# A change to a kernel

A Trainium2 kernel in raw Bass. Each change is traced through the code before it is run; then its result is given, and at the end why.

## The inputs

From the reference program:

~~~python
kernel_name = 'mk_sandwich_d1_jaxref_r2_701821'
_drawn_inputs = setup_inputs
def setup_inputs(seed: int=0):
    np.random.seed(seed)
    _w = jnp.asarray
    def _L0_attn_setup():
        import jax, jax.numpy as jnp
        import numpy as np
        B, S, H, NH = (8, 2048, 512, 16)
        HD = H // NH
        EPS_ATTN = 1e-06
        EPS_LN = 1e-12
        key = jax.random.key(seed)
        ks = jax.random.split(key, 10)
        s = 1.0 / np.sqrt(H)
        return {'input_tensor': jax.random.normal(ks[0], (B, S, H), dtype=jnp.float32), 'attention_mask': jnp.zeros((B, S), dtype=jnp.int32), 'Wq': jax.random.normal(ks[1], (H, H), dtype=jnp.float32) * s, 'bq': jnp.zeros((H,), dtype=jnp.float32), 'Wk': jax.random.normal(ks[2], (H, H), dtype=jnp.float32) * s, 'bk': jnp.zeros((H,), dtype=jnp.float32), 'Wv': jax.random.normal(ks[3], (H, H), dtype=jnp.float32) * s, 'bv': jnp.zeros((H,), dtype=jnp.float32), 'Wd': jax.random.normal(ks[4], (H, H), dtype=jnp.float32) * s, 'bd': jnp.zeros((H,), dtype=jnp.float32), 'gamma': jnp.ones((H,), dtype=jnp.float32), 'beta': jnp.zeros((H,), dtype=jnp.float32)}
    _L0_attn_in = _L0_attn_setup()
    def _L0_ffn_setup():
        import jax, jax.numpy as jnp
        import numpy as np
        B, N, D = (4, 1024, 512)
        SPARSITY = 0.01
        key = jax.random.key(seed)
        k1, k2, k3 = jax.random.split(key, 3)
        x = jax.random.normal(k1, (B, N, D), dtype=jnp.float32)
        spatial = jax.random.normal(k2, (D, D), dtype=jnp.float32) * 0.02
        freq = jnp.fft.fft(spatial, axis=-1)
        k = int(D * SPARSITY)
        mag = jnp.abs(freq)
        kth = jax.lax.top_k(mag, k)[0][:, -1:]
        w_sparse = jnp.where(mag >= kth, freq, 0.0 + 0j)
        bias = jax.random.normal(k3, (D,), dtype=jnp.float32) * 0.01
        return {'x': x, 'w_freq_real': jnp.real(w_sparse).astype(jnp.float32), 'w_freq_imag': jnp.imag(w_sparse).astype(jnp.float32), 'bias': bias}
    _L0_ffn_in = _L0_ffn_setup()
    _d = {'L0_attn_input_tensor': _L0_attn_in['input_tensor'], 'L0_attn_attention_mask': _L0_attn_in['attention_mask'], 'L0_attn_Wq': _L0_attn_in['Wq'], 'L0_attn_bq': _L0_attn_in['bq'], 'L0_attn_Wk': _L0_attn_in['Wk'], 'L0_attn_bk': _L0_attn_in['bk'], 'L0_attn_Wv': _L0_attn_in['Wv'], 'L0_attn_bv': _L0_attn_in['bv'], 'L0_attn_Wd': _L0_attn_in['Wd'], 'L0_attn_bd': _L0_attn_in['bd'], 'L0_attn_gamma': _L0_attn_in['gamma'], 'L0_attn_beta': _L0_attn_in['beta'], 'L0_ffn_w_freq_real': _L0_ffn_in['w_freq_real'], 'L0_ffn_w_freq_imag': _L0_ffn_in['w_freq_imag'], 'L0_ffn_bias': _L0_ffn_in['bias']}
    _x0 = _d['L0_attn_input_tensor']
    _d['L0_attn_input_tensor'] = jax.random.normal(jax.random.fold_in(jax.random.key(seed), 1), (8, 2048, 512), dtype=_x0.dtype)
    del _x0
    return _d
def setup_inputs(seed=0):
    import zlib
    import numpy as np
    out = dict(_drawn_inputs(seed))
    spreads = {'L0_attn_bq': (0.0, 2.0),
     'L0_attn_bk': (0.0, 2.0),
     'L0_attn_bv': (0.0, 0.1),
     'L0_attn_bd': (0.0, 0.1),
     'L0_attn_gamma': (1.0, 0.2),
     'L0_attn_beta': (0.0, 0.1)}
    factors = {'L0_attn_Wq': 8.0, 'L0_attn_Wk': 8.0, 'L0_attn_Wv': 4.908, 'L0_ffn_bias': 21.837}
    for name, (base, spread) in spreads.items():
        noise = np.random.default_rng([zlib.crc32(name.encode()), seed]).standard_normal(out[name].shape)
        drawn = base * np.exp(spread * noise) if base else spread * noise
        out[name] = jnp.asarray(drawn.astype(out[name].dtype))
    for name, factor in factors.items():
        out[name] = (out[name] * factor).astype(out[name].dtype)
    return out
~~~

## The kernel

This version passes the check below. Parts that the changes do not touch are left out, as marked.

~~~python
from contextlib import ExitStack
import concourse.bass as bass
from concourse import mybir
P = 128
TPG = 4
F32 = mybir.dt.float32
F32R = mybir.dt.float32r
I32 = mybir.dt.int32
U32 = mybir.dt.uint32
ALU = mybir.AluOpType
ACT = mybir.ActivationFunctionType
EPS_LN = 1e-5
EPS_INNER = 1e-12
EPS_ATTN = 1e-6
RSQRT_MAGIC = 1597463007
NEWTON = 3
def ticks(i, c):
    return c * 4 + (i - 3)
def two_back(i, c):
    return c * 4 - 4 if i < 2 else c * 4 + (i - 5)
def steps(b, i, c):
    return c * 4 + (i - 3) + b * 3
def back(i, c, n):
    return (i - n, c) if i >= n else (i - n + TPG, c - 1)
def wait(eng, sem, count):
    if isinstance(count, int) and count <= 0:
        return
    eng.wait_ge(sem, count + 1)
# ... lines 29 to 31 left out
def build(nc, x, wq, wk, wv, wd, bq, bk, bv, bd, gamma, beta, wr, wi, fbias, dft, consts, spread_f, out):
    ROWS, D = x.shape
    C = D // P
    B = 8
    NG = ROWS // (B * P * TPG)
    NH = 16
    GR = TPG * P
    assert C == 4 and NG == 4 and D == 512 and GR == 512
    with ExitStack() as ctx:
        def sb(name, shape, dt=F32):
            return ctx.enter_context(nc.sbuf_tensor(name, shape, dt))
        def sem(name):
            return ctx.enter_context(nc.semaphore(name))
        def sems(name):
            return [sem(f"{name}{i}") for i in range(TPG)]
        q_T = sb("q_T", [P, C, NG * GR])
        w_qT = sb("w_qT", [P, 2, C, D], F32R)
# ... lines 49 to 51 left out
        w_dT = sb("w_dT", [P, C, D])
        kvw = sb("kvw", [P, 2, C, D], F32R)
        act_T = sb("act_T", [P, 2, C, GR], F32R)
# ... lines 55 to 61 left out
        kv_T = sb("kv_T", [P, C, P])
# ... lines 63 to 75 left out
        bq1_col = sb("bq1_col", [P, C])
        nbq_col = sb("nbq_col", [P, C])
# ... lines 78 to 98 left out
        k1, e_k, k_f, e_q = (work[:, 2 * j:2 * j + 2, :] for j in range(4))
# ... lines 100 to 107 left out
        banks = [ctx.enter_context(nc.psum_tensor(f"bank{i}", [P, D], F32)) for i in range(8)]
        kx_ps = banks[0:4]
        hs_ps = banks[0:2]
        den_ps, zrow_ps = banks[2], banks[3]
        zb_ps = [banks[3], banks[2]]
        mm_ps = banks[4:6]
        t_ps = banks[6:8]
        def setup_sems(names):
            return [sem(n) for n in names.split()]
# ... lines 117 to 129 left out
        xthi, rq_ok, eq_ok, rk_ok, ek_ok, khi_ok, x1hi_ok, kx_act, kvwhi, den_ok, zhi_ok, qhi_ok = by_act[:12]
# ... lines 131 to 133 left out
        ln1_ok, xtlo, q_ok, k1_ok, k_ok, klo_ok, ksum_ok, kx_dve, kv_ok, kvwlo, z_ok, zlo_ok, qp_ok, r1g_ok, h_ok = by_dve[:15]
        bn_ok, mv_ok, (rs_ok, nm_ok, rsy_ok, x3lo, fin_ok), x2_ok = by_dve[15:18], by_dve[18:21], by_dve[21:26], by_dve[26:]
        by_pe = made_by("q_ps kx_done ksum_ps kv_ps kvw_ps d_ps dt_ps zt_ps zb_done hs_done x3t_ps y_ps") + sems("x1t_ps") + sems("k_ps")
        q_ps, kx_done, ksum_ps, kv_ps, kvw_ps, d_ps, dt_ps, zt_ps, zb_done, hs_done, x3t_ps, y_ps = by_pe[:12]
# ... lines 138 to 144 left out
        def _(sp):
            start(sp, by_sp)
            def load_xa(i, c, first_row):
                wait(sp, x1f_ok[i], c - 1)
                sp.dma_start(xa[:, i, :], x[bass.ds(first_row + i * P, P), :]).then_inc(xa_in[i], 16)
            def load_xb(i, c, first_row):
                wait(sp, x2_ok[i], c - 1)
                sp.dma_start(xb[:, i, :], x[bass.ds(first_row + i * P, P), :]).then_inc(xb_in[i], 16)
# ... lines 153 to 170 left out
            sp.dma_start(x1f[:, 0, :], fbias.partition_broadcast(P)).then_inc(w_in3, 16)
            sp.dma_start(x1f[:, 1, :], bd.partition_broadcast(P)).then_inc(w_in3, 16)
            sp.wait_ge(setup_done, 1)
            def batch(b, last):
                row = b * (NG * GR)
                for i in range(TPG):
                    load_xb(i, b * NG + 1, row)
                for g in range(NG):
                    wrapped = last and g == NG - 1
                    for i in range(TPG):
                        load_xa(i, b * NG + (g + 2), 0 if wrapped else row + (g + 1) * GR)
                for k in range(NG * TPG + TPG):
                    g, i = divmod(k, TPG)
                    if k >= TPG:
                        store(i, b * NG + g, row + (g - 1) * GR)
                    if g + 1 < NG:
                        load_xb(i, b * NG + (g + 2), row + (g + 1) * GR)
# ... lines 188 to 246 left out
        def _(act):
            start(act, by_act)
            def copy(dst, src):
                return act.activation(dst, src, ACT.Copy)
            def make_x1f(i, c):
                wait(act, ln1_ok, c)
                wait(act, x1t_ps[i], c - 1)
                wait(act, x1lo_ok[i], c - 1)
                act.activation(x1f[:, i, :], xa[:, i, :], ACT.Identity, bias=nm1[:, i:i + 1], scale=r1[:, i:i + 1]).then_inc(x1f_ok[i], 1)
            def xt_hi(i, c):
                wait(act, x1t_ps[i], c)
                wait(act, k_ps[i], c - 1)
                copy(act_T[:, 0, :, i * P:(i + 1) * P], t_ps[i % 2][:].rearrange("p (c n) -> p c n", c=C)).then_inc(xthi, 1)
            def exp_q(u, c):
                wait(act, q_ps, ticks(u, c))
                wait(act, q_ok, two_back(u, c))
                act.activation(e_q[:, u % 2, :], mm_ps[u % 2][:], ACT.Relu, bias=nbq_col[:, u:u + 1], scale=-1.0).then_inc(rq_ok, 1)
                wait(act, rq_ok, ticks(u, c))
                act.activation(e_q[:, u % 2, :], e_q[:, u % 2, :], ACT.Exp, scale=-1.0).then_inc(eq_ok, 1)
            def split_x1(i, c, b):
                wait(act, kx_done, c * 4 - 4)
                wait(act, y_ps, b * (NG * TPG))
                wait(act, x1f_ok[i], c)
                copy(x1_hi[i], x1f[:, i, :]).then_inc(x1hi_ok, 1)
# ... lines 271 to 280 left out
            def copy_den(c):
                wait(act, d_ps, c)
                wait(act, dt_ps, c - 1)
                copy(den_sb, den_ps[0:NH, :]).then_inc(den_ok, 1)
            def z_hi(c):
                wait(act, zt_ps, c)
                wait(act, zb_done, c * 4 - 4)
                copy(z_hl[:, 0, :], den_ps[0:NH, :]).then_inc(zhi_ok, 1)
            def q_hi(i, c, g, before):
                wait(act, qp_ok, c * 4)
                wait(act, hs_done, before)
                copy(act_T[:, 0, :, i * P:(i + 1) * P], q_T[:, :, bass.ds(g * GR + i * P, P)]).then_inc(qhi_ok, 1)
            def root(j, i, c):
                wait(act, mv_ok[j], ticks(i, c))
                eps = 0 if j else 1
                act.activation(sd[:, j:j + 1], mv[:, j, 1:2], ACT.Sqrt, bias=eps_col[:, eps:eps + 1]).then_inc(sd_ok[j], 1)
            def normalise(j, dst, src, done):
                act.activation(dst, src, ACT.Identity, bias=nm[:, j:j + 1], scale=rs[:, j:j + 1]).then_inc(done, 1)
            def make_n(i):
                normalise(0, h[:, i % 2, :], h[:, i % 2, :], n_ok)
            def make_u(i):
                normalise(1, h[:, i % 2, :], h[:, i % 2, :], u_ok)
            def make_x3(i, c):
                wait(act, x3t_ps, two_back(i, c))
                normalise(2, x3[:, i % 2, :], x2[:, i, :], x3_ok)
            def x3_hi(i, c):
                wait(act, x3t_ps, ticks(i, c))
                wait(act, y_ps, two_back(i, c))
                copy(x3_T[:, i % 2, 0, :, :], t_ps[i % 2][:].rearrange("p (c n) -> p c n", c=C)).then_inc(x3hi, 1)
            def y_root(i, c):
                wait(act, y_ps, ticks(i, c))
                act.activation(junk, mm_ps[i % 2][:], ACT.Square, accum_out=ssq[:, i % 2:i % 2 + 1]).then_inc(ysq_ok, 1)
                wait(act, ysq_ok, ticks(i, c))
                act.activation(sd_y[:, i % 2:i % 2 + 1], ssq[:, i % 2:i % 2 + 1], ACT.Sqrt, bias=eps_col[:, 0:1], scale=1.0 / D).then_inc(sdy_ok, 1)
# ... lines 315 to 326 left out
                make_x1f(i, 1)
            for i in range(TPG):
                xt_hi(i, 1)
            def phase1(c, b, more):
                exp_q(0, c)
                exp_q(1, c)
                split_x1(0, c, b)
                split_x1(1, c, b)
                exp_q(2, c)
                split_x1(2, c, b)
                split_x1(3, c, b)
                exp_q(3, c)
                make_x1f(0, c + 1)
                make_x1f(1, c + 1)
                for i in range(TPG):
                    exp_k(i, c)
                    if i < 2:
                        make_x1f(i + 2, c + 1)
                    if more:
                        xt_hi(i, c + 1)
                    split_k(i, c)
            def slot(i, c, b, prev, coming=None, den=None):
                one, two, three, four = (back(i, c, n) if prev or i >= n else None for n in (1, 2, 3, 4))
                if coming is not None:
                    q_hi(*coming)
                if den is not None:
                    copy_den(den)
                if two:
                    root(2, *two)
                if three:
                    x3_hi(*three)
                root(0, i, c)
                if one:
                    root(1, *one)
                wait(act, nm_ok, steps(b, i, c))
                make_n(i)
                if four:
                    y_root(*four)
                if one:
                    make_u(one[0])
                if two:
                    make_x3(*two)
            def phase2(c, b, g, prev, more):
                done = c * 4 - 4
                slot(0, c, b, prev, (1, c, g, done), c + 1 if more else None)
                if more:
                    z_hi(c + 1)
                slot(1, c, b, prev, (2, c, g, done))
                slot(2, c, b, prev, (3, c, g, done))
                slot(3, c, b, prev, (0, c + 1, g + 1, c * 4 - 3) if more else None)
            def phase2_end(c, b):
                root(2, 2, c)
                x3_hi(1, c)
                wait(act, nm_ok, steps(b, 0, c + 1))
                make_x3(2, c)
                y_root(0, c)
                x3_hi(2, c)
                y_root(1, c)
                root(1, 3, c)
                wait(act, nm_ok, steps(b, 1, c + 1))
                make_u(3)
                xt_hi(0, c + 1)
                xt_hi(1, c + 1)
                root(2, 3, c)
                wait(act, nm_ok, steps(b, 2, c + 1))
                make_x3(3, c)
                y_root(2, c)
                x3_hi(3, c)
                xt_hi(2, c + 1)
                xt_hi(3, c + 1)
                y_root(3, c)
            with act.Fori(0, B) as b:
                with act.Fori(0, NG - 1) as g:
                    phase1(act.snap(b * NG + g + 1), b, True)
                c3 = act.snap(b * NG + NG)
                phase1(c3, b, False)
                wait(act, kx_done, c3 * 4)
                for j in (0, 2):
                    copy(kx_T[:, j, :], kx_ps[j][:]).then_inc(kx_act, 1)
                c0 = act.snap(b * NG + 1)
                copy_den(c0)
                z_hi(c0)
                for u in range(C):
                    wait(act, kvw_ps, b * C + (u + 1))
                    copy(kvw[:, 0, u, :], banks[u][:]).then_inc(kvwhi, 1)
                q_hi(0, c0, 0, c0 * 4 - 4)
                phase2(c0, b, 0, False, True)
                with act.Fori(1, NG - 1) as g:
# ... lines 415 to 419 left out
        def _(dve):
# ... lines 421 to 463 left out
            def ln1_stats(i, c):
                dve.wait_ge(xa_in[i], c * 16)
                dve.bn_stats(stats[:, i, :], xa[:, i, :]).then_inc(ln1_bn, 1)
# ... lines 467 to 492 left out
            def xt_lo(i, c):
                wait(dve, xthi, ticks(i, c))
                s = slice(i * P, (i + 1) * P)
                dve.tensor_tensor(act_T[:, 1, :, s], t_ps[i % 2][:].rearrange("p (c n) -> p c n", c=C),
                                  act_T[:, 0, :, s], ALU.subtract).then_inc(xtlo, 1)
            def q_feature(u, c, g):
                wait(dve, eq_ok, ticks(u, c))
                dve.scalar_tensor_tensor(out=q_T[:, u, bass.ds(g * GR, GR)], in0=mm_ps[u % 2][:], scalar=bq1_col[:, u:u + 1],
                                         in1=e_q[:, u % 2, :], op0=ALU.add, op1=ALU.max).then_inc(q_ok, 1)
            def k_bias(i, c):
                wait(dve, k_ps[i], c)
                wait(dve, ek_ok, two_back(i, c))
                dve.tensor_tensor(k1[:, i % 2, :], mm_ps[i % 2][:], bk1_bc[:], ALU.add).then_inc(k1_ok, 1)
# ... lines 506 to 510 left out
            def k_low(i, c):
                wait(dve, khi_ok, ticks(i, c))
                dve.tensor_tensor(k_lo[:, i % 2, :], k_f[:, i % 2, :], k_hi[:, i % 2, :], ALU.subtract).then_inc(klo_ok, 1)
            def phase1(c, g, more):
                for i in range(TPG):
                    ln1_stats(i, c + 1)
                q_feature(0, c, g)
                ln1_finish(c + 1, g)
                for u in range(1, C):
                    q_feature(u, c, g)
                k_bias(0, c)
                for i in range(TPG):
                    k_feature(i, c)
                    if more:
                        xt_lo(i, c + 1)
                    if i + 1 < TPG:
                        k_bias(i + 1, c)
                    k_low(i, c)
            def invert(c):
                wait(dve, dt_ps, c)
                wait(dve, zt_ps, c - 1)
                dve.reciprocal(z_row[:, :, 0:NH], zrow_ps[:, 0:TPG * NH].rearrange("p (t h) -> p t h", h=NH)).then_inc(z_ok, 1)
            def z_low(c):
                wait(dve, zhi_ok, c)
                dve.tensor_tensor(z_hl[:, 1, :], den_ps[0:NH, :], z_hl[:, 0, :], ALU.subtract).then_inc(zlo_ok, 1)
            def q_scaled(u, c, g):
                wait(dve, zb_done, ticks(u, c))
                rows = bass.ds(g * GR, GR)
                dve.tensor_tensor(q_T[:, u, rows], zb_ps[u % 2][:], q_T[:, u, rows], ALU.mult).then_inc(qp_ok, 1)
# ... lines 540 to 547 left out
            def moments(j, i, c):
                wait_apart(dve, bn_ok[j], ticks(i, c), pre, 3)
                dve.bn_aggr(mv[:, j, :], bn[:, j, :]).then_inc(mv_ok[j], 1)
            def scales(first, end, root_of, tile, step):
                wait(dve, sd_ok[root_of], tile)
                dve.reciprocal(rs[:, first:end], sd[:, first:end]).then_inc(rs_ok, 1)
                wait(dve, rs_ok, step)
                dve.scalar_tensor_tensor(out=nm[:, first:end], in0=mv[:, first:end, 0], scalar=-1.0, in1=rs[:, first:end],
                                         op0=ALU.mult, op1=ALU.mult).then_inc(nm_ok, 1)
            def add_x(i, c):
                wait(dve, u_ok, ticks(i, c))
                wait(dve, out_st[i], c * 16 - 16)
                dve.tensor_tensor(x2[:, i, :], xb[:, i, :], h[:, i % 2, :], ALU.add).then_inc(x2_ok[i], 1)
            def x3_low(i, c):
                wait(dve, x3hi, ticks(i, c))
                dve.tensor_tensor(x3_T[:, i % 2, 1, :, :], t_ps[i % 2][:].rearrange("p (c n) -> p c n", c=C),
                                  x3_T[:, i % 2, 0, :, :], ALU.subtract).then_inc(x3lo, 1)
            def finish(i, c):
                wait(dve, sdy_ok, ticks(i, c))
                dve.reciprocal(rs_y[:, i % 2:i % 2 + 1], sd_y[:, i % 2:i % 2 + 1]).then_inc(rsy_ok, 1)
                wait(dve, rsy_ok, ticks(i, c))
                dve.scalar_tensor_tensor(out=x2[:, i, :], in0=mm_ps[i % 2][:], scalar=rs_y[:, i % 2:i % 2 + 1],
                                         in1=x2[:, i, :], op0=ALU.mult, op1=ALU.add).then_inc(fin_ok, 1)
            def stats_u(i, c):
                wait(dve, gb_ok, ticks(i, c))
                stats_of(1, h[:, i % 2, :])
            def stats_x2(i, c):
                wait(dve, x2_ok[i], c)
                stats_of(2, x2[:, i, :])
            def slot(i, c, b, prev, z=None, scaled=()):
                one, two, three, four = (back(i, c, n) if prev or i >= n else None for n in (1, 2, 3, 4))
                if two:
                    add_x(*two)
                    wait(dve, x2_ok[two[0]], two[1])
                residual(i, c)
                if two:
                    stats_of(2, x2[:, two[0], :])
                wait(dve, h_ok, ticks(i, c))
                stats_of(0, h[:, i % 2, :])
                if one:
                    stats_u(*one)
                if two:
                    moments(2, *two)
                moments(0, i, c)
                if one:
                    moments(1, *one)
                if z is not None:
                    invert(z)
                if three:
                    x3_low(*three)
                if one:
                    scales(0, 3 if two else 2, 1, ticks(*one), steps(b, i, c))
                else:
                    scales(0, 1, 0, ticks(i, c), steps(b, i, c))
                for q in scaled:
                    q_scaled(*q)
                if four:
                    finish(*four)
            def phase2(c, b, g, prev, more):
                dve.tensor_copy(r1_g[:], r1_all[:, bass.ds(g * TPG, TPG)]).then_inc(r1g_ok, 1)
                slot(0, c, b, prev, c + 1 if more else None)
                if more:
                    z_low(c + 1)
                slot(1, c, b, prev, None, [(u, c + 1, g + 1) for u in (0, 1)] if more else ())
                slot(2, c, b, prev, None, [(u, c + 1, g + 1) for u in (2, 3)] if more else ())
                slot(3, c, b, prev)
            def phase2_end(c, b):
                add_x(2, c)
                stats_x2(2, c)
                moments(2, 2, c)
                x3_low(1, c)
                scales(2, 3, 2, ticks(2, c), steps(b, 0, c + 1))
                finish(0, c)
                x3_low(2, c)
                stats_u(3, c)
                moments(1, 3, c)
                scales(1, 2, 1, ticks(3, c), steps(b, 1, c + 1))
                finish(1, c)
                xt_lo(0, c + 1)
                add_x(3, c)
                stats_x2(3, c)
                moments(2, 3, c)
                xt_lo(1, c + 1)
                scales(2, 3, 2, ticks(3, c), steps(b, 2, c + 1))
                finish(2, c)
                x3_low(3, c)
                xt_lo(2, c + 1)
                xt_lo(3, c + 1)
                finish(3, c)
            for i in range(TPG):
                ln1_stats(i, 1)
            ln1_finish(1)
            for i in range(TPG):
                xt_lo(i, 1)
            with dve.Fori(0, B) as b:
                with dve.Fori(0, NG - 1) as g:
                    phase1(dve.snap(b * NG + g + 1), g, True)
                c3 = dve.snap(b * NG + NG)
                phase1(c3, NG - 1, False)
# ... lines 647 to 651 left out
                dve.scalar_tensor_tensor(out=ksum_h[:], in0=t_ps[1][:, 0:C * NH].rearrange("p (u h) -> p u h", h=NH), scalar=EPS_ATTN,
                                         in1=own_head, op0=ALU.add, op1=ALU.mult).then_inc(ksum_ok, 1)
                c0 = dve.snap(b * NG + 1)
                invert(c0)
                z_low(c0)
                for u in range(C):
                    q_scaled(u, c0, 0)
                wait(dve, kv_ps, b + 1)
                dve.tensor_tensor(kv_T[:], t_ps[0][:].rearrange("p (c n) -> p c n", c=C), mask4, ALU.mult).then_inc(kv_ok, 1)
                for u in range(C):
                    wait(dve, kvwhi, b * C + (u + 1))
                    dve.tensor_tensor(kvw[:, 1, u, :], banks[u][:], kvw[:, 0, u, :], ALU.subtract).then_inc(kvwlo, 1)
                phase2(c0, b, 0, False, True)
                with dve.Fori(1, NG - 1) as g:
                    phase2(dve.snap(b * NG + g + 1), b, g, True, True)
# ... lines 667 to 670 left out
        def _(pe):
            start(pe, by_pe)
            def split_product(dst, left_hi, left_lo, right_hi, right_lo, start, stop, **kw):
                pe.matmul(dst, left_hi, right_hi, start=start, stop=False, **kw)
                pe.matmul(dst, left_hi, right_lo, start=False, stop=False, **kw)
                return pe.matmul(dst, left_lo, right_hi, start=False, stop=stop, **kw)
# ... lines 677 to 697 left out
            def transpose_x1(i, c):
                wait(pe, x1f_ok[i], c)
                wait(pe, xtlo, two_back(i, c))
                for j in range(C):
                    mm = pe.transpose(t_ps[i % 2][:, j * P:(j + 1) * P], x1f[:, i, j * P:(j + 1) * P], ident)
                mm.then_inc(x1t_ps[i], 1)
            def project_q(u, c, b):
                wait(pe, xtlo, c * 4)
                if u < 2:
                    wait(pe, k1_ok, c * 4 - 4)
                    wait(pe, fin_ok, b * (NG * TPG))
                else:
                    wait(pe, q_ok, ticks(u - 2, c))
                for j in range(C):
                    o = slice(u * P, (u + 1) * P)
                    mm = split_product(mm_ps[u % 2][:], w_qT[:, 0, j, o], w_qT[:, 1, j, o], act_T[:, 0, j, :], act_T[:, 1, j, :],
                                       j == 0, j == C - 1)
                mm.then_inc(q_ps, 1)
            def project_k(i, c):
                if i < 2:
                    wait(pe, q_ok, ticks(i + 2, c))
                else:
                    wait(pe, k1_ok, ticks(i - 2, c))
                for j in range(C):
                    s = slice(i * P, (i + 1) * P)
                    mm = split_product(mm_ps[i % 2][:], act_T[:, 0, j, s], act_T[:, 1, j, s], w_kT[:, 0, j, :], w_kT[:, 1, j, :],
                                       j == 0, j == C - 1)
                mm.then_inc(k_ps[i], 1)
            def outer_kx(i, c, first):
                wait(pe, x1lo_ok[i], c)
                wait(pe, klo_ok, ticks(i, c))
                for j in range(C):
                    o = slice(j * P, (j + 1) * P)
                    mm = split_product(kx_ps[j][:], x1_hi[i][:, o], x1_lo[i][:, o], k_hi[:, i % 2, :], k_lo[:, i % 2, :],
                                       first, False, skip_group_check=True)
                mm.then_inc(kx_done, 1)
            def phase1(c, b, first, more):
                project_q(0, c, b)
                if not first:
                    outer_kx(2, c - 1, False)
                project_q(1, c, b)
                if not first:
                    outer_kx(3, c - 1, False)
                project_q(2, c, b)
                project_q(3, c, b)
                project_k(0, c)
                if more:
                    transpose_x1(0, c + 1)
                project_k(1, c)
                if more:
                    transpose_x1(1, c + 1)
                project_k(2, c)
                if more:
                    transpose_x1(2, c + 1)
                outer_kx(0, c, first)
                project_k(3, c)
                if more:
                    transpose_x1(3, c + 1)
                outer_kx(1, c, False)
            def denominators(c, g):
                wait(pe, qp_ok, c * 4 - 4)
                for u in range(C):
                    mm = pe.matmul(den_ps[0:NH, :], ksum_h[:, u, :], q_T[:, u, bass.ds(g * GR, GR)], start=(u == 0), stop=(u == C - 1))
                mm.then_inc(d_ps, 1)
            def turn_denominators(c):
                wait(pe, den_ok, c)
                pe.matmul(zrow_ps[:, 0:NH], ident, ones[:, 0:NH], start=True, stop=True)
                for t in range(TPG):
                    mm = pe.transpose(zrow_ps[:, t * NH:(t + 1) * NH], den_sb[:, t * P:(t + 1) * P], ident[0:NH, 0:NH])
                mm.then_inc(dt_ps, 1)
            def turn_back(c):
                wait(pe, z_ok, c)
                for t in range(TPG):
                    mm = pe.transpose(den_ps[:, t * P:(t + 1) * P], z_row[:, t, :], ident)
                mm.then_inc(zt_ps, 1)
            def spread_z(u, c):
                wait(pe, zlo_ok, c)
                if u >= 2:
                    wait(pe, qp_ok, ticks(u - 2, c))
                pe.matmul(zb_ps[u % 2][:], spread[:, u, :], z_hl[:, 0, :], start=True, stop=False)
                pe.matmul(zb_ps[u % 2][:], spread[:, u, :], z_hl[:, 1, :], start=False, stop=True).then_inc(zb_done, 1)
# ... lines 779 to 787 left out
            def transpose_x3(i, c):
                wait(pe, x3_ok, ticks(i, c))
                wait(pe, x3lo, two_back(i, c))
                for j in range(C):
                    mm = pe.transpose(t_ps[i % 2][:, j * P:(j + 1) * P], x3[:, i % 2, j * P:(j + 1) * P], ident)
                mm.then_inc(x3t_ps, 1)
            def ffn(i, c):
                wait(pe, x3lo, ticks(i, c))
                wait(pe, fin_ok, two_back(i, c))
                pe.matmul(mm_ps[i % 2][:], pick[:, 0, :], bias_rows[:], start=True, stop=False)
                for j in range(C):
                    mm = split_product(mm_ps[i % 2][:], x3_T[:, i % 2, 0, j, :], x3_T[:, i % 2, 1, j, :], w_m[:, 0, j, :], w_m[:, 1, j, :],
                                       False, j == C - 1)
                mm.then_inc(y_ps, 1)
            def phase2(c, g, prev, more):
                if more:
                    denominators(c + 1, g + 1)
                for i in range(TPG):
                    attention(i, c)
                    if more:
                        if i == 0:
                            turn_denominators(c + 1)
                        elif i < 3:
                            spread_z(2 * i - 2, c + 1)
                            spread_z(2 * i - 1, c + 1)
                    if prev or i == 3:
                        transpose_x3(*back(i, c, 3))
                    if prev:
                        ffn(i, c - 1)
                    if more and i == 0:
                        turn_back(c + 1)
            def phase2_end(c):
                transpose_x3(1, c)
                ffn(0, c)
                transpose_x3(2, c)
                ffn(1, c)
                wait(pe, x3lo, c * 4 - 1)
                transpose_x1(0, c + 1)
                ffn(2, c)
                transpose_x1(1, c + 1)
                wait(pe, xtlo, c * 4 + 2)
                transpose_x3(3, c)
                transpose_x1(2, c + 1)
                wait(pe, x3lo, c * 4)
                transpose_x1(3, c + 1)
                ffn(3, c)
            pe.wait_ge(setup_done, 1)
            for i in range(TPG):
                transpose_x1(i, 1)
            with pe.Fori(0, B) as b:
                wait(pe, h_ok, b * (NG * TPG))
                wait(pe, qp_ok, b * (NG * TPG))
                phase1(pe.snap(b * NG + 1), b, True, True)
                with pe.Fori(1, NG - 1) as g:
                    phase1(pe.snap(b * NG + g + 1), b, False, True)
                c3 = pe.snap(b * NG + NG)
                phase1(c3, b, False, False)
                outer_kx(2, c3, False)
                outer_kx(3, c3, False)
                wait(pe, kacc_ok, c3 * 4)
# ... lines 848 to 853 left out
                wait(pe, ksum_ok, b + 1)
                c0 = pe.snap(b * NG + 1)
                denominators(c0, 0)
                turn_denominators(c0)
                for u in range(C):
                    if u == 1:
                        turn_back(c0)
                    if u == 3:
                        spread_z(0, c0)
                        spread_z(1, c0)
                    o = slice(u * P, (u + 1) * P)
                    for j in range(C):
                        pe.matmul(t_ps[0][:, o], w_vT[:, j, o], kx_T[:, j, o], start=(j == 0), stop=False)
                    mm = pe.matmul(t_ps[0][:, o], bv_bc[:, o], k_acc[:, o], start=False, stop=True)
                mm.then_inc(kv_ps, 1)
                spread_z(2, c0)
                spread_z(3, c0)
                wait(pe, kv_ok, b + 1)
                wait(pe, qp_ok, c0 * 4)
                for u in range(C):
                    pe.matmul(banks[u][:], kv_T[:, u, :], w_dT[:, u, :], start=True, stop=True).then_inc(kvw_ps, 1)
                wait(pe, kvwlo, b * C + C)
                phase2(c0, 0, False, True)
                with pe.Fori(1, NG - 1) as g:
# ... lines 878 to 892 left out
def kernel(**inputs):
# ... lines 894 to 908 left out
    aps = {n: nc.dram_tensor(f"{n}_dram", v.shape, F32, kind="ExternalInput").ap() for n, v in arrays.items()}
    out = nc.dram_tensor("out_dram", x.shape, F32, kind="ExternalOutput").ap()
# ... lines 911 to 914 left out
~~~

## The check

Each version is built for the chip and then run in the instruction-level simulator with its race detector on. The run must end, and the outputs must be finite and agree with the reference within bounds. A version can fail by a data race, a semaphore race, a deadlock, NaN or inf, wrong values, a read of memory that it has not written, or a refusal by the build. The simulator fills memory that was never written with NaN and refuses most reads of bytes that still belong to an earlier tile.

## Change 1, to the kernel above

~~~diff
--- before.py
+++ after.py
@@ -19,7 +19,7 @@
 def two_back(i, c):
     return c * 4 - 4 if i < 2 else c * 4 + (i - 5)
 def steps(b, i, c):
-    return c * 4 + (i - 3) + b * 3
+    return c * 4 + (i - 3) + b * 2
 def back(i, c, n):
     return (i - n, c) if i >= n else (i - n + TPG, c - 1)
 def wait(eng, sem, count):
@@ -110,6 +110,7 @@
         hs_ps = banks[0:2]
         den_ps, zrow_ps = banks[2], banks[3]
         zb_ps = [banks[3], banks[2]]
+        kvw_banks = banks[0:2] + banks[4:6]
         mm_ps = banks[4:6]
         t_ps = banks[6:8]
         def setup_sems(names):
@@ -171,14 +172,16 @@
             sp.dma_start(x1f[:, 0, :], fbias.partition_broadcast(P)).then_inc(w_in3, 16)
             sp.dma_start(x1f[:, 1, :], bd.partition_broadcast(P)).then_inc(w_in3, 16)
             sp.wait_ge(setup_done, 1)
+            for i in range(TPG):
+                load_xa(i, 2, GR)
             def batch(b, last):
                 row = b * (NG * GR)
                 for i in range(TPG):
                     load_xb(i, b * NG + 1, row)
-                for g in range(NG):
-                    wrapped = last and g == NG - 1
+                for g in range(2, NG + 2):
+                    wrapped = last and g >= NG
                     for i in range(TPG):
-                        load_xa(i, b * NG + (g + 2), 0 if wrapped else row + (g + 1) * GR)
+                        load_xa(i, b * NG + (g + 1), 0 if wrapped else row + g * GR)
                 for k in range(NG * TPG + TPG):
                     g, i = divmod(k, TPG)
                     if k >= TPG:
@@ -257,10 +260,10 @@
                 wait(act, x1t_ps[i], c)
                 wait(act, k_ps[i], c - 1)
                 copy(act_T[:, 0, :, i * P:(i + 1) * P], t_ps[i % 2][:].rearrange("p (c n) -> p c n", c=C)).then_inc(xthi, 1)
-            def exp_q(u, c):
+            def exp_q(u, c, q_banks=mm_ps * 2):
                 wait(act, q_ps, ticks(u, c))
                 wait(act, q_ok, two_back(u, c))
-                act.activation(e_q[:, u % 2, :], mm_ps[u % 2][:], ACT.Relu, bias=nbq_col[:, u:u + 1], scale=-1.0).then_inc(rq_ok, 1)
+                act.activation(e_q[:, u % 2, :], q_banks[u][:], ACT.Relu, bias=nbq_col[:, u:u + 1], scale=-1.0).then_inc(rq_ok, 1)
                 wait(act, rq_ok, ticks(u, c))
                 act.activation(e_q[:, u % 2, :], e_q[:, u % 2, :], ACT.Exp, scale=-1.0).then_inc(eq_ok, 1)
             def split_x1(i, c, b):
@@ -327,17 +330,22 @@
                 make_x1f(i, 1)
             for i in range(TPG):
                 xt_hi(i, 1)
-            def phase1(c, b, more):
-                exp_q(0, c)
-                exp_q(1, c)
+            def phase1(c, b, more, first=False):
+                q_banks = banks[0:4] if first else mm_ps * 2
+                exp_q(0, c, q_banks)
+                exp_q(1, c, q_banks)
+                if first:
+                    make_x1f(0, c + 1)
+                    make_x1f(1, c + 1)
                 split_x1(0, c, b)
                 split_x1(1, c, b)
-                exp_q(2, c)
+                exp_q(2, c, q_banks)
                 split_x1(2, c, b)
                 split_x1(3, c, b)
-                exp_q(3, c)
-                make_x1f(0, c + 1)
-                make_x1f(1, c + 1)
+                exp_q(3, c, q_banks)
+                if not first:
+                    make_x1f(0, c + 1)
+                    make_x1f(1, c + 1)
                 for i in range(TPG):
                     exp_k(i, c)
                     if i < 2:
@@ -349,7 +357,7 @@
                 one, two, three, four = (back(i, c, n) if prev or i >= n else None for n in (1, 2, 3, 4))
                 if coming is not None:
                     q_hi(*coming)
-                if den is not None:
+                if den is not None and prev:
                     copy_den(den)
                 if two:
                     root(2, *two)
@@ -358,10 +366,12 @@
                 root(0, i, c)
                 if one:
                     root(1, *one)
+                if four:
+                    y_root(*four)
                 wait(act, nm_ok, steps(b, i, c))
                 make_n(i)
-                if four:
-                    y_root(*four)
+                if den is not None and not prev:
+                    copy_den(den)
                 if one:
                     make_u(one[0])
                 if two:
@@ -375,28 +385,27 @@
                 slot(2, c, b, prev, (3, c, g, done))
                 slot(3, c, b, prev, (0, c + 1, g + 1, c * 4 - 3) if more else None)
             def phase2_end(c, b):
+                wait(act, hs_done, c * 4)
+                for i in range(TPG):
+                    xt_hi(i, c + 1)
                 root(2, 2, c)
+                root(1, 3, c)
+                wait(act, nm_ok, steps(b, 0, c + 1))
+                make_u(3)
+                make_x3(2, c)
                 x3_hi(1, c)
-                wait(act, nm_ok, steps(b, 0, c + 1))
-                make_x3(2, c)
+                root(2, 3, c)
+                wait(act, nm_ok, steps(b, 1, c + 1))
+                make_x3(3, c)
                 y_root(0, c)
                 x3_hi(2, c)
                 y_root(1, c)
-                root(1, 3, c)
-                wait(act, nm_ok, steps(b, 1, c + 1))
-                make_u(3)
-                xt_hi(0, c + 1)
-                xt_hi(1, c + 1)
-                root(2, 3, c)
-                wait(act, nm_ok, steps(b, 2, c + 1))
-                make_x3(3, c)
+                x3_hi(3, c)
                 y_root(2, c)
-                x3_hi(3, c)
-                xt_hi(2, c + 1)
-                xt_hi(3, c + 1)
                 y_root(3, c)
             with act.Fori(0, B) as b:
-                with act.Fori(0, NG - 1) as g:
+                phase1(act.snap(b * NG + 1), b, True, True)
+                with act.Fori(1, NG - 1) as g:
                     phase1(act.snap(b * NG + g + 1), b, True)
                 c3 = act.snap(b * NG + NG)
                 phase1(c3, b, False)
@@ -405,10 +414,11 @@
                     copy(kx_T[:, j, :], kx_ps[j][:]).then_inc(kx_act, 1)
                 c0 = act.snap(b * NG + 1)
                 copy_den(c0)
-                z_hi(c0)
                 for u in range(C):
+                    if u == 2:
+                        z_hi(c0)
                     wait(act, kvw_ps, b * C + (u + 1))
-                    copy(kvw[:, 0, u, :], banks[u][:]).then_inc(kvwhi, 1)
+                    copy(kvw[:, 0, u, :], kvw_banks[u][:]).then_inc(kvwhi, 1)
                 q_hi(0, c0, 0, c0 * 4 - 4)
                 phase2(c0, b, 0, False, True)
                 with act.Fori(1, NG - 1) as g:
@@ -495,9 +505,9 @@
                 s = slice(i * P, (i + 1) * P)
                 dve.tensor_tensor(act_T[:, 1, :, s], t_ps[i % 2][:].rearrange("p (c n) -> p c n", c=C),
                                   act_T[:, 0, :, s], ALU.subtract).then_inc(xtlo, 1)
-            def q_feature(u, c, g):
+            def q_feature(u, c, g, q_banks=mm_ps * 2):
                 wait(dve, eq_ok, ticks(u, c))
-                dve.scalar_tensor_tensor(out=q_T[:, u, bass.ds(g * GR, GR)], in0=mm_ps[u % 2][:], scalar=bq1_col[:, u:u + 1],
+                dve.scalar_tensor_tensor(out=q_T[:, u, bass.ds(g * GR, GR)], in0=q_banks[u][:], scalar=bq1_col[:, u:u + 1],
                                          in1=e_q[:, u % 2, :], op0=ALU.add, op1=ALU.max).then_inc(q_ok, 1)
             def k_bias(i, c):
                 wait(dve, k_ps[i], c)
@@ -511,13 +521,17 @@
             def k_low(i, c):
                 wait(dve, khi_ok, ticks(i, c))
                 dve.tensor_tensor(k_lo[:, i % 2, :], k_f[:, i % 2, :], k_hi[:, i % 2, :], ALU.subtract).then_inc(klo_ok, 1)
-            def phase1(c, g, more):
-                for i in range(TPG):
-                    ln1_stats(i, c + 1)
-                q_feature(0, c, g)
-                ln1_finish(c + 1, g)
-                for u in range(1, C):
-                    q_feature(u, c, g)
+            def phase1(c, g, more, first=False):
+                if first:
+                    for u in range(C):
+                        q_feature(u, c, g, banks[0:4])
+                else:
+                    for i in range(TPG):
+                        ln1_stats(i, c + 1)
+                    q_feature(0, c, g)
+                    ln1_finish(c + 1, g)
+                    for u in range(1, C):
+                        q_feature(u, c, g)
                 k_bias(0, c)
                 for i in range(TPG):
                     k_feature(i, c)
@@ -612,35 +626,42 @@
                 slot(2, c, b, prev, None, [(u, c + 1, g + 1) for u in (2, 3)] if more else ())
                 slot(3, c, b, prev)
             def phase2_end(c, b):
+                xt_lo(0, c + 1)
                 add_x(2, c)
                 stats_x2(2, c)
+                for i in range(1, TPG):
+                    xt_lo(i, c + 1)
+                stats_u(3, c)
                 moments(2, 2, c)
+                moments(1, 3, c)
+                scales(1, 3, 1, ticks(3, c), steps(b, 0, c + 1))
+                for i in range(2):
+                    ln1_stats(i, c + 2)
                 x3_low(1, c)
-                scales(2, 3, 2, ticks(2, c), steps(b, 0, c + 1))
-                finish(0, c)
-                x3_low(2, c)
-                stats_u(3, c)
-                moments(1, 3, c)
-                scales(1, 2, 1, ticks(3, c), steps(b, 1, c + 1))
-                finish(1, c)
-                xt_lo(0, c + 1)
                 add_x(3, c)
                 stats_x2(3, c)
                 moments(2, 3, c)
-                xt_lo(1, c + 1)
-                scales(2, 3, 2, ticks(3, c), steps(b, 2, c + 1))
+                ln1_stats(2, c + 2)
+                scales(2, 3, 2, ticks(3, c), steps(b, 1, c + 1))
+                ln1_stats(3, c + 2)
+                finish(0, c)
+                x3_low(2, c)
+                ln1_finish(c + 2, 0)
+                finish(1, c)
+                x3_low(3, c)
                 finish(2, c)
-                x3_low(3, c)
-                xt_lo(2, c + 1)
-                xt_lo(3, c + 1)
                 finish(3, c)
             for i in range(TPG):
                 ln1_stats(i, 1)
             ln1_finish(1)
             for i in range(TPG):
                 xt_lo(i, 1)
+            for i in range(TPG):
+                ln1_stats(i, 2)
+            ln1_finish(2, 0)
             with dve.Fori(0, B) as b:
-                with dve.Fori(0, NG - 1) as g:
+                phase1(dve.snap(b * NG + 1), 0, True, True)
+                with dve.Fori(1, NG - 1) as g:
                     phase1(dve.snap(b * NG + g + 1), g, True)
                 c3 = dve.snap(b * NG + NG)
                 phase1(c3, NG - 1, False)
@@ -652,15 +673,18 @@
                 dve.scalar_tensor_tensor(out=ksum_h[:], in0=t_ps[1][:, 0:C * NH].rearrange("p (u h) -> p u h", h=NH), scalar=EPS_ATTN,
                                          in1=own_head, op0=ALU.add, op1=ALU.mult).then_inc(ksum_ok, 1)
                 c0 = dve.snap(b * NG + 1)
-                invert(c0)
-                z_low(c0)
-                for u in range(C):
-                    q_scaled(u, c0, 0)
                 wait(dve, kv_ps, b + 1)
                 dve.tensor_tensor(kv_T[:], t_ps[0][:].rearrange("p (c n) -> p c n", c=C), mask4, ALU.mult).then_inc(kv_ok, 1)
+                invert(c0)
                 for u in range(C):
+                    if u == 2:
+                        z_low(c0)
+                        q_scaled(0, c0, 0)
+                        q_scaled(1, c0, 0)
                     wait(dve, kvwhi, b * C + (u + 1))
-                    dve.tensor_tensor(kvw[:, 1, u, :], banks[u][:], kvw[:, 0, u, :], ALU.subtract).then_inc(kvwlo, 1)
+                    dve.tensor_tensor(kvw[:, 1, u, :], kvw_banks[u][:], kvw[:, 0, u, :], ALU.subtract).then_inc(kvwlo, 1)
+                q_scaled(2, c0, 0)
+                q_scaled(3, c0, 0)
                 phase2(c0, b, 0, False, True)
                 with dve.Fori(1, NG - 1) as g:
                     phase2(dve.snap(b * NG + g + 1), b, g, True, True)
@@ -701,20 +725,25 @@
                 for j in range(C):
                     mm = pe.transpose(t_ps[i % 2][:, j * P:(j + 1) * P], x1f[:, i, j * P:(j + 1) * P], ident)
                 mm.then_inc(x1t_ps[i], 1)
-            def project_q(u, c, b):
+            def project_q(u, c, first=False):
                 wait(pe, xtlo, c * 4)
-                if u < 2:
+                if first:
+                    wait(pe, h_ok, c * 4 - 4)
+                    wait(pe, qp_ok, c * 4 - 4)
+                elif u < 2:
                     wait(pe, k1_ok, c * 4 - 4)
-                    wait(pe, fin_ok, b * (NG * TPG))
                 else:
                     wait(pe, q_ok, ticks(u - 2, c))
                 for j in range(C):
                     o = slice(u * P, (u + 1) * P)
-                    mm = split_product(mm_ps[u % 2][:], w_qT[:, 0, j, o], w_qT[:, 1, j, o], act_T[:, 0, j, :], act_T[:, 1, j, :],
+                    mm = split_product((banks[u] if first else mm_ps[u % 2])[:], w_qT[:, 0, j, o], w_qT[:, 1, j, o], act_T[:, 0, j, :], act_T[:, 1, j, :],
                                        j == 0, j == C - 1)
                 mm.then_inc(q_ps, 1)
-            def project_k(i, c):
-                if i < 2:
+            def project_k(i, c, first):
+                if i < 2 and first:
+                    wait(pe, k1_ok, c * 4 - 4)
+                    wait(pe, fin_ok, c * 4 - 5 + i)
+                elif i < 2:
                     wait(pe, q_ok, ticks(i + 2, c))
                 else:
                     wait(pe, k1_ok, ticks(i - 2, c))
@@ -726,31 +755,32 @@
             def outer_kx(i, c, first):
                 wait(pe, x1lo_ok[i], c)
                 wait(pe, klo_ok, ticks(i, c))
+                if first:
+                    wait(pe, q_ok, c * 4)
                 for j in range(C):
                     o = slice(j * P, (j + 1) * P)
                     mm = split_product(kx_ps[j][:], x1_hi[i][:, o], x1_lo[i][:, o], k_hi[:, i % 2, :], k_lo[:, i % 2, :],
                                        first, False, skip_group_check=True)
                 mm.then_inc(kx_done, 1)
-            def phase1(c, b, first, more):
-                project_q(0, c, b)
+            def phase1(c, first, more):
                 if not first:
+                    project_q(0, c)
                     outer_kx(2, c - 1, False)
-                project_q(1, c, b)
-                if not first:
+                    project_q(1, c)
                     outer_kx(3, c - 1, False)
-                project_q(2, c, b)
-                project_q(3, c, b)
-                project_k(0, c)
+                    project_q(2, c)
+                    project_q(3, c)
+                project_k(0, c, first)
                 if more:
                     transpose_x1(0, c + 1)
-                project_k(1, c)
+                project_k(1, c, first)
                 if more:
                     transpose_x1(1, c + 1)
-                project_k(2, c)
+                project_k(2, c, first)
                 if more:
                     transpose_x1(2, c + 1)
                 outer_kx(0, c, first)
-                project_k(3, c)
+                project_k(3, c, first)
                 if more:
                     transpose_x1(3, c + 1)
                 outer_kx(1, c, False)
@@ -800,12 +830,14 @@
                                        False, j == C - 1)
                 mm.then_inc(y_ps, 1)
             def phase2(c, g, prev, more):
-                if more:
+                if more and prev:
                     denominators(c + 1, g + 1)
                 for i in range(TPG):
                     attention(i, c)
                     if more:
                         if i == 0:
+                            if not prev:
+                                denominators(c + 1, g + 1)
                             turn_denominators(c + 1)
                         elif i < 3:
                             spread_z(2 * i - 2, c + 1)
@@ -817,31 +849,32 @@
                     if more and i == 0:
                         turn_back(c + 1)
             def phase2_end(c):
+                wait(pe, x3lo, c * 4 - 3)
+                for i in range(TPG):
+                    transpose_x1(i, c + 1)
+                wait(pe, xtlo, c * 4 + 4)
                 transpose_x3(1, c)
+                project_q(0, c + 1, True)
                 ffn(0, c)
                 transpose_x3(2, c)
+                project_q(1, c + 1, True)
                 ffn(1, c)
-                wait(pe, x3lo, c * 4 - 1)
-                transpose_x1(0, c + 1)
+                transpose_x3(3, c)
                 ffn(2, c)
-                transpose_x1(1, c + 1)
-                wait(pe, xtlo, c * 4 + 2)
-                transpose_x3(3, c)
-                transpose_x1(2, c + 1)
-                wait(pe, x3lo, c * 4)
-                transpose_x1(3, c + 1)
+                project_q(2, c + 1, True)
                 ffn(3, c)
+                project_q(3, c + 1, True)
             pe.wait_ge(setup_done, 1)
             for i in range(TPG):
                 transpose_x1(i, 1)
+            for u in range(C):
+                project_q(u, 1, True)
             with pe.Fori(0, B) as b:
-                wait(pe, h_ok, b * (NG * TPG))
-                wait(pe, qp_ok, b * (NG * TPG))
-                phase1(pe.snap(b * NG + 1), b, True, True)
+                phase1(pe.snap(b * NG + 1), True, True)
                 with pe.Fori(1, NG - 1) as g:
-                    phase1(pe.snap(b * NG + g + 1), b, False, True)
+                    phase1(pe.snap(b * NG + g + 1), False, True)
                 c3 = pe.snap(b * NG + NG)
-                phase1(c3, b, False, False)
+                phase1(c3, False, False)
                 outer_kx(2, c3, False)
                 outer_kx(3, c3, False)
                 wait(pe, kacc_ok, c3 * 4)
@@ -854,24 +887,23 @@
                 wait(pe, ksum_ok, b + 1)
                 c0 = pe.snap(b * NG + 1)
                 denominators(c0, 0)
-                turn_denominators(c0)
                 for u in range(C):
-                    if u == 1:
-                        turn_back(c0)
-                    if u == 3:
-                        spread_z(0, c0)
-                        spread_z(1, c0)
                     o = slice(u * P, (u + 1) * P)
                     for j in range(C):
                         pe.matmul(t_ps[0][:, o], w_vT[:, j, o], kx_T[:, j, o], start=(j == 0), stop=False)
                     mm = pe.matmul(t_ps[0][:, o], bv_bc[:, o], k_acc[:, o], start=False, stop=True)
                 mm.then_inc(kv_ps, 1)
+                turn_denominators(c0)
+                wait(pe, kv_ok, b + 1)
+                for u in range(C):
+                    if u == 2:
+                        turn_back(c0)
+                    if u == 3:
+                        spread_z(0, c0)
+                        spread_z(1, c0)
+                    pe.matmul(kvw_banks[u][:], kv_T[:, u, :], w_dT[:, u, :], start=True, stop=True).then_inc(kvw_ps, 1)
                 spread_z(2, c0)
                 spread_z(3, c0)
-                wait(pe, kv_ok, b + 1)
-                wait(pe, qp_ok, c0 * 4)
-                for u in range(C):
-                    pe.matmul(banks[u][:], kv_T[:, u, :], w_dT[:, u, :], start=True, stop=True).then_inc(kvw_ps, 1)
                 wait(pe, kvwlo, b * C + C)
                 phase2(c0, 0, False, True)
                 with pe.Fori(1, NG - 1) as g:
~~~

### Trace

1. Hunks in order.
- `steps`: 3 extra counts per batch become 2 (`nm_ok`, `rs_ok`).
- New `kvw_banks`: banks 0, 1, 4, 5.
- SP: four `load_xa(i, 2, GR)` before the batches; the batch loop runs g = 2..5.
- ACT `exp_q`: a `q_banks` argument (default `mm_ps * 2`).
- ACT `phase1`: with `first`, banks 0 to 3, and `make_x1f(0/1, c + 1)` moved ahead of `split_x1`.
- ACT `slot`: `copy_den` and `y_root` move.
- ACT `phase2_end`: `xt_hi` goes first, with two `nm_ok` waits.
- ACT batch: first `phase1` peeled; `z_hi` moved; `kvw_banks`.
- DVE: `q_feature` banks; `phase1` first form without LN1; `phase2_end` reordered with `ln1_*` for c + 2; prologue adds LN1 of chunk 2; `invert`, `z_low`, `q_scaled` move.
- PE: `project_q` of a batch's first chunk moves to the prologue and `phase2_end`; `project_k` and `outer_kx` get waits; `phase2`, `phase2_end` and the kv/kvw block are reordered.

2. `steps`. Each batch has 16 slots with one `scales` each, and `phase2_end` now has two, so 18. For b = 0: slot (0, 1) gives 1, slot (3, 4) gives 16, the end gives `steps(0, 0, 5)` = 17 and `steps(0, 1, 5)` = 18. For b = 1, c = 5, i = 0: 20 - 3 + 2 = 19. A middle one, b = 4, c = 17: 68 - 3 + 8 = 73 = 18·4 + 1. The last, b = 7, c = 33, i = 1: 132 - 2 + 14 = 144 = 18·8. The counts agree.

3. SP. Chunk 2 is loaded before the batches. Batch 0 then loads g = 2, 3, 4, 5, that is chunks 3, 4, 5, 6 at rows 1024, 1536, 2048, 2560. Chunk 5 is batch 1's first, so the rows fit. In the last batch g = 4 and 5 load row 0 as filler. `load_xa(i, 2)` waits on `x1f_ok[i]` for 1, which `make_x1f(i, 1)` on ACT's prologue supplies. Does SP stop before `load_xb(i, 1)`? Those four loads wait only on the prologue's `x1f_ok`, so it does not.

4. Prologue on DVE and PE. `ln1_stats(i, 1)`, `ln1_finish(1)`, `xt_lo(i, 1)`, then `ln1_stats(i, 2)` on `xa_in[i]` ≥ 32, and `ln1_finish(2, 0)`. PE transposes chunk 1 and runs `project_q(u, 1, True)` for u = 0..3: `wait(pe, xtlo, 4)` is met by the four `xt_lo`, and the waits for `h_ok` and `qp_ok` have count 0 and are skipped. The results land in banks 0 to 3 and `q_ps` reaches 4. `ln1_finish` is partly left out; what it waits on is not visible, though in the old code it ran for chunk 2 inside phase 1 after the first `q_feature`.

5. ACT's first pass through `phase1(1, 0, True, True)`, b = 0. In queue order: `exp_q(0, 1, q_banks)` waits `q_ps` 1, reads bank 0. `exp_q(1, ...)` reads bank 1; its `q_ok` wait is `two_back(1, 1)` = 0, nothing. Next come the moved calls `make_x1f(0, 2)` and `make_x1f(1, 2)`, and only after them `split_x1(0, 1, b)` and `split_x1(1, 1, b)`.

6. What does `make_x1f(0, 2)` wait for? `wait(act, ln1_ok, 2)`: DVE's prologue. `wait(act, x1t_ps[0], 1)`: PE's prologue. `wait(act, x1lo_ok[0], 1)`: x1_lo of tile 0, chunk 1. The meaning of that count is fixed by `outer_kx`, where `wait(pe, x1lo_ok[i], c)` precedes a product of chunk c's `x1_lo[i]`. With the +1 in `wait`, the semaphore must reach 2, one beyond the 1 that the start-up convention supplies.

7. Who raises `x1lo_ok[0]` for chunk 1? The body of x1lo is left out. It yields the low part that pairs with `x1_hi[i]` in `split_product(kx_ps[j][:], x1_hi[i][:, o], x1_lo[i][:, o], ...)`, the remainder after the rounding `copy(x1_hi[i], x1f[:, i, :]).then_inc(x1hi_ok, 1)`. A remainder needs the rounded value, and `x1hi_ok` exists to announce it; no printed line waits on it, so its waiter sits in an unprinted part. The increment for chunk 1 of tile 0 is in `split_x1(0, 1, b)`, which now stands behind `make_x1f(0, 2)` on the same queue.

8. Can ACT pass over the stalled instruction? The Trainium skill's page on the PSUM buffer states that ScalarE, VectorE and GpSimdE queues are strict FIFO; only TensorE pulls weight loads ahead. So `split_x1(0, 1, b)` cannot run before `make_x1f(0, 2)` does. ACT waits for x1_lo, x1_lo waits for x1_hi, and x1_hi is behind ACT's own wait. That is a cycle on the first trip, b = 0.

9. Was it open in the old order? There `split_x1(0)`, `split_x1(1)`, `exp_q(2)`, `split_x1(2)`, `split_x1(3)` and `exp_q(3)` came before `make_x1f(0, c + 1)`, so all splits of chunk c were queued ahead. The new branch `if not first` keeps that for other chunks; only the first form inverts it.

10. Suppose the unseen x1lo did not wait for x1_hi. Then `make_x1f(0, 2)` overwrites `x1f[:, 0, :]` with chunk 2, and `split_x1(0, 1, b)`, whose `wait(act, x1f_ok[i], c)` is a lower bound already met, would copy chunk 2 into `x1_hi[0]` for chunk 1's product. The kx sums would be wrong. Either way the moved lines are at fault; no reading of the unseen body rescues the version, since `x1f` has one slot per tile.

11. Who else stops? DVE runs `q_feature(0, 1)` and `q_feature(1, 1)`, then waits on `eq_ok` for 3, which `exp_q(2)`, behind the stuck ACT call, would supply. PE runs `project_k(0, 1, True)` and reaches `transpose_x1(0, 2)`, which waits `x1f_ok[0]` for 2, and that is the stuck call itself. SP stalls in `load_xa(0, 3)` on the same count. Nothing outside the cycle raises `x1lo_ok[0]`.

12. Remaining places, briefly. `project_k(0, 1, first)` waits `k1_ok` 0 and `fin_ok` -1 + 0, both skipped; for c = 5 it is `fin_ok` 15, tile (2, 4), the last reader of bank 4, and i = 1 asks for 16, tile (3, 4) in bank 5; closed. `outer_kx(0, c, True)` overwrites banks 0 to 3 after `wait(pe, q_ok, c * 4)`, which covers the four `q_feature` reads; the ACT reads precede them through `eq_ok`. In PE's `phase2_end`, `transpose_x1(2, c + 1)` needs `xtlo` 4c + 1, and ACT's `xt_hi` and DVE's `xt_lo(0, c + 1)` come first there; no cycle shows. Here DVE's `add_x(2, c)` between `xt_lo(0)` and `xt_lo(1)` needs `u_ok` from ACT's last slot, already queued ahead of `phase2_end`.

13. kvw block: bank 4 and 5 writes by `kvw_banks[2]` and `[3]` follow `kv_ok`, which DVE raises after its last phase 1 reads of `mm_ps`; its readers finish before `wait(pe, kvwlo, b * C + C)`. Nothing worse than step 8 is reached earlier, since the stop falls in the first phase 1 of batch 0.

14. Weighing. The cycle of steps 6 to 8 is certain on every schedule, because it rests on ACT's queue order and not on timing. An outcome other than this deadlock (step 10) would be possible only if the unseen producer ignored x1_hi, which its role makes implausible. The forecast is a deadlock in the first chunk.

Verdict before the run: it deadlocks (chance of passing: 3 in 100).

### Result

The version deadlocked.

~~~text
DeadlockException: Deadlock detected!
simulate(): machine quiescent with 8 timeline(s) still parked — deadlock:
  Core 0: ACT waits for PL, PL waits for ACT.
  The program has branches, so an instruction said to be still to come may never run.
  Core 0: ACT is stuck at I-777 (Activation, kernel.py:258): x1lo_ok0 (Sem134) is 1 and must be >= 2. PL I-524 (TensorTensor, kernel.py:204) would add 1, but PL is stuck at it.
  Core 0: PL is stuck at I-524 (TensorTensor, kernel.py:204): x1hi_ok (Sem144) is 1 and must be >= 2. ACT I-789 (Activation, kernel.py:253) would add 1, but comes 5 instructions after I-777, where ACT is stuck; 11 more instructions would add to it.
  Core 0: PE is stuck at I-4481 (FusedRegOps, just before kernel.py:726): x1f_ok0 (Sem159) is 2 and must be >= 3. ACT I-777 (Activation, kernel.py:258) would add 1, but ACT is stuck at it; 2 more instructions would add to it.
  Core 0: SP is stuck at I-4382 (FusedRegOps, just before kernel.py:150): x1f_ok0 (Sem159) is 2 and must be >= 3. ACT I-777 (Activation, kernel.py:258) would add 1, but ACT is stuck at it; 2 more instructions would add to it.
  Core 0: DVE is stuck at I-1763 (TensorScalarPtr, kernel.py:510): eq_ok (Sem140) is 3 and must be >= 4. ACT I-762 (Activation, kernel.py:268) adds 1 on each pass of its loop, and ACT is stuck in that loop at I-777; 11 more instructions would add to it.
~~~

## Trying a fix

Steps 6 to 8 found this cycle: I-777 is `make_x1f(0, 2)` with `x1lo_ok0` at 1 of 2; PL's I-524 needs I-789, `split_x1(0, 1, b)`. The first form's two calls must follow both splits; there they still precede `exp_q(2, c, q_banks)`.

~~~diff
--- before.py
+++ after.py
@@ -335,9 +335,9 @@
                 exp_q(0, c, q_banks)
                 exp_q(1, c, q_banks)
+                split_x1(0, c, b)
+                split_x1(1, c, b)
                 if first:
                     make_x1f(0, c + 1)
                     make_x1f(1, c + 1)
-                split_x1(0, c, b)
-                split_x1(1, c, b)
                 exp_q(2, c, q_banks)
                 split_x1(2, c, b)
~~~

Both splits now read `x1f` before the overwrite and raise `x1hi_ok`, so PL can raise `x1lo_ok` for tiles 0 and 1. The other waits of `make_x1f` are supplied earlier. PL's left-out order is the first risk: it likely takes tiles 0 and 1 before anything that needs `exp_q(2)`. The reordered `phase2_end` and the kv block were not reached by the failed run; their printed counts agree, so a pass is likely. Chance of passing: 83 in 100.

The patched version deadlocked.

~~~text
DeadlockException: Deadlock detected!
simulate(): machine quiescent with 28 timeline(s) still parked — deadlock:
  core 0 I-1119: parked on SemWait { wait: SyncWait { sync_type: semaphore, id: 185, ant_name: Some("nm_ok"), wait_mode: sem_ge_reg, wait_value: None, wait_reg: Some("Activation_tmp_1116") }, receive_overhead_ns: 8 }
  core 0 I-1121: parked on DeviceAcquire { device: Engine { engine: Activation, component: WAIT_STAGE }, role: OTHER, parts: DeviceParts { mask: 65535, mode: 0 } }
  core 0 I-2184: parked on SemWait { wait: SyncWait { sync_type: semaphore, id: 199, ant_name: Some("dt_ps"), wait_mode: sem_ge_reg, wait_value: None, wait_reg: Some("DVE_tmp_2153") }, receive_overhead_ns: 11 }
  core 0 I-3713: parked on DeviceAcquire { device: Engine { engine: PE, component: WAIT_STAGE }, role: OTHER, parts: DeviceParts { mask: 65535, mode: 0 } }
[cut]
~~~

### A second try, on top of the first

The first cycle no longer shows; another that it hid does, against trace step 12. The message, cut, parks ACT on `nm_ok`, DVE on `dt_ps`, and names PE without a semaphore. In `slot(0, c, b, False, ...)` ACT now calls `copy_den(den)` after its `nm_ok` wait and `make_n(i)`. DVE still calls `invert(z)`, waiting for `dt_ps`, before the `scales` that raises `nm_ok`. `dt_ps` comes from `turn_denominators`, which waits for `den_ok` from that same `copy_den`. The move of `copy_den` set this off. With `prev` true it stays ahead. A repair must let `scales` precede `invert` when `prev` is false. Moving `copy_den` back would also do, but undoes an intended line.

~~~diff
--- before.py
+++ after.py
@@ -606,5 +606,5 @@
                 if one:
                     moments(1, *one)
-                if z is not None:
+                if z is not None and prev:
                     invert(z)
                 if three:
@@ -614,4 +614,6 @@
                 else:
                     scales(0, 1, 0, ticks(i, c), steps(b, i, c))
+                if z is not None and not prev:
+                    invert(z)
                 for q in scaled:
                     q_scaled(*q)
~~~

`scales` needs only `root(0, i, c)`, which ACT reaches before its `nm_ok` wait; then `make_n`, `copy_den`, `turn_denominators` and `invert` follow in turn, and `z_low` still comes after. No count changes. Slots with `prev` true keep their order, where `copy_den` precedes the wait. The risk is a third fault in `phase2_end` or the next batch's first chunk, not yet known to have run; their printed waits show no cycle, so a pass is likely. Chance of passing: 84 in 100.

The patched version passed the check.

The pass confirms both reorderings together; the patched version was not run on a chip. The first patch cures the first ring and gives up `make_x1f`'s lead over the first two splits; the second patch cures the second ring.

Four wordings are false. "must follow both splits": each call needs its own tile's split. "against trace step 12": that step's "no cycle shows" concerns `phase2_end`. "needs only `root(0, i, c)`": `scales` also waits for `rs_ok`, from its own reciprocal. "must let `scales` precede `invert`" is too strong: the sentence after it names another repair, which was not run. PL's order was guessed.

## Why change 1 failed

The rule is that a wait must not precede, on an in-order queue, the instruction its producer needs. The order comes from the code, FIFO from the PSUM skill page, and the Pool link from the first message. The kernel before change 1 queued all four `split_x1` calls before `make_x1f`.

The second ring falls under the same rule, in a ring through ACT, DVE and PE; PE's link is read from the code, since the cut message names no semaphore for it. Before change 1, `copy_den` stood ahead of ACT's `nm_ok` wait in that slot too, so DVE's `invert` could come before `scales`.

A chip would hang too: its queues and semaphores form the same rings.

The trace in hindsight. The forecast was right. Steps 6 to 8 decided it. Step 7 rested on the unprinted x1lo body; the first message settles its link to `x1hi_ok`. Step 11's stalls of DVE, PE and SP match that message as well.

Step 12 is false in "both skipped": the skip needs a Python int, while c comes from `pe.snap`. Both waits are issued, for `k1_ok` ≥ 1 and `fin_ok` ≥ 0, and are likely met from the start value. Step 5 makes the same slip in calling its `q_ok` wait of count 0 "nothing": that c comes from `act.snap`, so the wait is issued, for `q_ok` ≥ 1.

The trace listed the moved `copy_den` in step 1 but never followed it, so it missed the second ring, which the first try's run showed and the patched version no longer has. Step 10's wrong-values alternative did not arise.

To carry over. When a call is moved on an in-order engine queue, earlier or later, follow each wait that now stands ahead of it or belongs to it through the other engines to the producer, and check that no link of that chain is an instruction now queued behind that wait; do this for every moved call, as with `make_x1f` and `copy_den` here.
